# A change to a kernel

A Trainium2 kernel in raw Bass. Each change is traced through the code before it is run; then its result is given, and at the end why.

## The inputs

From the reference program:

~~~python
kernel_name = 'mk_gnn_preln_d2_gnn_r8_3ab9ff'
~~~

The reference program's inputs, by name, type and shape:

~~~text
x: float32 [12500, 64]
src: int32 [400000]
dst: int32 [400000]
edge_attr_64: float32 [400000, 64]
edge_weight: float32 [400000]
L0_gnn_W: float32 [64, 64]
L0_gnn_b: float32 [64]
L1_gnn_global_attr: float32 [512, 64]
L1_gnn_W1: float32 [192, 64]
L1_gnn_b1: float32 [64]
L1_gnn_W2: float32 [64, 64]
L1_gnn_b2: float32 [64]
L1_gnn_W3: float32 [64, 64]
L1_gnn_b3: float32 [64]
L1_gnn_g1: float32 [64]
L1_gnn_bt1: float32 [64]
L1_gnn_g2: float32 [64]
L1_gnn_bt2: float32 [64]
L1_gnn_g3: float32 [64]
L1_gnn_bt3: float32 [64]
~~~

## The kernel

This version passes the check below. Parts that the changes do not touch are left out, as marked.

~~~python
import concourse.bass as bass
from concourse import mybir
from contextlib import ExitStack
N = 12500
E = 400000
D = 64
P = 128
B = -(-N // P)
LAST = N - (B - 1) * P
NPAD = B * P
W = D + 1
T = 25
TT = E // P
CS = TT // T
ST = 5
KS = T // ST
KB = ST * B
UB = 5
# ... lines 19 to 25 stand in the diff
HC = HV * HT
TG = 17
CA = 61
# ... lines 29 to 33 left out
KEY = SPAN * B
KH = KEY // 2
RA = TA * SPAN
# ... lines 37 to 43 stand in the diff
NU = -(-E // UNIT)
NL = 27
LR = 6
PPC = 9
NP = 2 * NL * PPC + LR
PR = 6
ON_ACT = (1, 4, 6, 9, 11, 14, 16)
MADE = [sum((j in ON_ACT) == (n in ON_ACT) for j in range(1, n + 1)) for n in range(2 * PPC + 1)]
NG = 7
GB = B // NG
# ... lines 54 to 65 left out
def gnn_kernel(nc, x, src, dst, ea, ew, w0, b0, gattr, w1, b1, w2, b2, w3, b3, g1, bt1, g2, bt2, g3, bt3, out):
    f32, bf16, f16, i32 = mybir.dt.float32, mybir.dt.bfloat16, mybir.dt.float16, mybir.dt.int32
    ALU, ACT, AX = mybir.AluOpType, mybir.ActivationFunctionType, mybir.AxisListType
    ds = bass.ds
# ... lines 70 to 84 left out
    with ctx:
        def sb(name, shape, dt=f32):
            return ctx.enter_context(nc.sbuf_tensor(name, shape, dt))
        def sem(name):
            return ctx.enter_context(nc.semaphore(name))
        VT = sb("VT", [P, (B + 1) * P])
        AT = sb("AT", [P, (B + 1) * P])
        Hs = sb("Hs", [P, B * D])
        S1 = sb("S1", [P, HP // 2 + 1 + UB * T * W])
# ... lines 94 to 97 left out
        DB = (HU + HV) * HG // 2
        dst_all = AT[0:CA, DB:DB + P * TG].bitcast(i32)
        dst_rest = AT[0:NB, DB + P * TG:DB + P * TG + P * TA].bitcast(i32)
        EB = HP // 2 + 1
        hi_b = S1[:, 0:EB].bitcast(bf16)[:, 0:HP]
        src_i = S1[:, EB + 3 * T * W:EB + 3 * T * W + TT].bitcast(i32)
        es = S1[:, EB:EB + UB * T * W].rearrange("p (q t w) -> p q t w", q=UB, t=T)
# ... lines 105 to 107 left out
        ld = S1[:, LB:LB + LR * UT * W].rearrange("p (q t w) -> p q t w", q=LR, t=UT)
        poh = Hs[:, 0:PR * UNIT].rearrange("p (q n) -> p q n", q=PR)
        xgat = S1[:, 0:T * D]
# ... lines 111 to 117 stand in the diff
        hi_i = VT[:, DB:DB + TT].bitcast(i32)
        v_b = VT[:, DB + TT:DB + TT + HP // 2 + 1].bitcast(bf16)[:, 0:HP]
        zrow = VT[0:NU * P - E // UT, 12100:12100 + UT * W]
        orow = VT[0:1, 11000:11000 + (B + 1) * ST]
        c1 = VT[0:B, 0:NP]
        c2 = VT[0:B, 1000:1000 + NP]
        Rl = AT[:, 0:COLS]
        sq_s = AT[:, COLS:2 * COLS]
        o_rows = VT[:, 0:2 * GC].rearrange("p (q n) -> p q n", q=2)
# ... lines 127 to 129 left out
        hg1, xc1, sq1, hT1 = pair_bufs(VT[:, 3200:3200 + 8 * GC])
        hg2, xc2, sq2, hT2 = pair_bufs(S1[:, 0:8 * GC])
        csum = sb("csum", [HR, HV * ST])
        sel_u = sb("sel_u", [HR, HU])
        row_u = sb("row_u", [P, 2])
        cntT = sb("cntT", [HV * ST, HU])
        tot_u = sb("tot_u", [HU, 2])
        off_u = sb("off_u", [HU, HV * ST])
        pick = sb("pick", [HU, HU, 2])
        nrow = sb("nrow", [1, B])
# ... lines 140 to 150 stand in the diff
        gew = sb("gew", [P, 2, T])
        drel = sb("drel", [P, T])
        prel = sb("prel", [P, 2, UT])
        iota_i = sb("iota_i", [P, P], i32)
        iota_f = sb("iota_f", [P, P])
        iota_b = sb("iota_b", [P, P], bf16)
        mod_i = sb("mod_i", [P, P], i32)
        pid_i = sb("pid_i", [P, 1], i32)
        pid_f = sb("pid_f", [P, 1])
        pmod_i = sb("pmod_i", [P, 1], i32)
        pmod_f = sb("pmod_f", [P, 1])
        ident = sb("ident", [P, P])
# ... lines 163 to 169 stand in the diff
        stf = sb("stf", [B, 8])
        bases2 = sb("bases2", [P, NP])
        beta_i = sb("beta_i", [1, NP], i32)
        tau_i = sb("tau_i", [1, NP], i32)
        mm_i = sb("mm_i", [P, 2], i32)
        mm_f = sb("mm_f", [P, 2])
        tmm_i = sb("tmm_i", [NB, 2, TA], i32)
        tmm_f = sb("tmm_f", [NB, 2, TA])
        bmm_i = sb("bmm_i", [NB, 2], i32)
# ... lines 179 to 181 left out
        base_w = sb("base_w", [P, 2], i32)
        bases = sb("bases", [P, 2 * RB])
        bases_i = sb("bases_i", [1, 2 * RB], i32)
# ... lines 185 to 210 left out
        iotak_i = S1[:, EB:EB + KEY].bitcast(i32)
        iotar_i = S1[:, EB + 700:EB + 700 + KB].bitcast(i32)
        iotap_i = S1[:, EB + 1200:EB + 1200 + NP].bitcast(i32)
        node_i = S1[:, EB + 1700:EB + 1700 + B].bitcast(i32)
        tio_i = S1[0:TB, EB + 1800:EB + 1800 + RA].bitcast(i32)
        slot_i = S1[:, EB + 2000:EB + 2000 + RA].bitcast(i32)
        slot_f = S1[:, EB + 2200:EB + 2200 + RA]
        slot_m = S1[:, EB + 2400:EB + 2400 + RA]
        mod_f = S1[:, EB + 2600:EB + 2600 + P]
        rt_i = S1[:, EB + 2800:EB + 2800 + 2 * HR].rearrange("p (k n) -> p k n", k=2).bitcast(i32)
# ... lines 221 to 228 stand in the diff
        gcol = sb("gcol", [D, 1])
        brow = sb("brow", [P, D])
# ... lines 231 to 244 left out
        rank_ps = [bank(4, KB), bank(7, KB)]
# ... lines 246 to 258 left out
        row_ps = bank(4, (B + 1) * ST, 2)
# ... lines 260 to 288 left out
        s_rb = sem("row_bases_product")
        s_ou = sem("row_offsets_ready")
# ... lines 291 to 304 stand in the diff
        s_col = sem("payload_column_ready")
        s_es = [sem(f"edge_rows_loaded_{q}") for q in range(UB)]
        s_sc = [sem(f"edge_rows_scattered_{q}") for q in range(UB)]
# ... lines 308 to 350 left out
        s_rc = sem("reciprocals_ready")
# ... lines 352 to 374 left out
        s_b1 = sem("first_bias_ready")
        s_y = sem("normed_ready")
# ... lines 377 to 383 stand in the diff
            def load_rows(c, q):
                sp.dma_start(src_c[:, q, :], src_v[:, ds(c * T, T)]).then_inc(s_es[q], 16)
                sp.dma_start(es[:, q, :, 0:D],
                             ea_v[:, ds(c * T * D, T * D)].rearrange("p (t d) -> p t d", d=D)).then_inc(s_es[q], 16)
            def load_x(to):
                sp.dma_start(to[:, 0:(B - 1) * D].rearrange("p (b d) -> p b d", d=D),
                             x[0:(B - 1) * P, :].rearrange("(b p) d -> p b d", p=P)).then_inc(s_in, 16)
                sp.dma_start(to[0:LAST, (B - 1) * D:B * D], x[(B - 1) * P:N, :]).then_inc(s_in, 16)
            def load_batches(g, b, nb):
                sp.wait_ge(s_ak, g)
                for n in range(3):
                    a = tile_v[n][ds(b * TA, nb * TA), :]
                    sp.dma_start(arow_i[0:nb * TA, n, :], a.bitcast(i32) if n == 2 else a).then_inc(s_al, 16)
            def load_chunk(c, q):
                for to, a in zip((gsrc_i, gdst_i, gew), chunk_of):
                    sp.dma_start(to[:, q, 0:TG], a[ds(c * P, P), :]).then_inc(s_gm[q], 16)
            def refill(c, q, rounds):
                sp.wait_ge(s_sc[q], 16 * T * rounds)
# ... lines 402 to 417 left out
            sp.dma_start(brow[:, :], b0.rearrange("(o d) -> o d", o=1).broadcast_to([P, D])).then_inc(s_w, 16)
            load_chunk(0, 0)
            load_chunk(1, 1)
            for n in range(3):
                a = tile_v[n][0:TA, :]
                sp.dma_start(arow_i[0:TA, n, :], a.bitcast(i32) if n == 2 else a).then_inc(s_al, 16)
# ... lines 424 to 429 left out
            for i in range(NG):
# ... lines 431 to 435 left out
                if i == 1:
# ... lines 437 to 441 left out
                    with nc.allow_non_contiguous_dma(reason="one row for all partitions"):
                        sp.dma_start(bases[:, :], base_d.rearrange("(o c) f -> o (c f)", o=1).broadcast_to([P, 2 * RB])).then_inc(s_bl, 16)
# ... lines 444 to 452 left out
            for q in range(UB):
                sp.wait_ge(s_sc[q], 16 * T * (NI + 2))
            def load_unit(p, q):
                r = sp.value_load(tau_i[0:1, ds(p, 1)], min_val=0, max_val=(NU - 1) * P)
                sp.dma_start(ld[:, q, :, :].rearrange("p t w -> p (t w)"), units_v[ds(r, P), :]).then_inc(s_ld[q], 16)
# ... lines 458 to 472 left out
            def load_reciprocals(h):
                with nc.allow_non_contiguous_dma(reason="one row for 64 partitions"):
                    sp.dma_start(Hs[0:D, :], rec_d[:, h * COLS:(h + 1) * COLS].broadcast_to([D, COLS])).then_inc(s_rl, 16)
            for c in range(2 * NL + 2, CA):
                next_chunk(c, c % 2)
                if c == 2 * NL + 3:
                    sp.wait_ge(s_vt, 1)
                    sp.dma_start(cnt_d, VT[D:W, 0:NPAD]).then_inc(s_cs, 16)
                    sp.wait_ge(s_cs, 16)
                    sp.dma_start(cnt_s[:, :], cnt_d.rearrange("o (p f) -> (o p) f", p=P)).then_inc(s_cl, 16)
                if c == 2 * NL + 4:
                    sp.wait_ge(s_rc, 1)
# ... lines 485 to 494 left out
            with sp.If(extra > 0), sp.Fori(0, extra) as i:
                sp.wait_ge(s_fok, i + 1)
                for to, a in zip((gsrc_i, gdst_i, gew), all_v):
                    sp.dma_start(to[:, 0, :], a[ds(i * P, P), :]).then_inc(s_fl, 16)
# ... lines 499 to 504 left out
            sp.dma_start(out[(B - 1) * P:N, :], o_rows[0:LAST, (NG - 1) % 2, GC - D:GC]).then_inc(s_out[(NG - 1) % 2], 16)
# ... lines 506 to 508 left out
        def _(pool):
# ... lines 510 to 521 left out
            def scatter(c, q):
                pool.wait_ge(s_pos, c + 1)
                pool.wait_ge(s_col, c + 1)
                pool.sem_inc(s_pace, 1)
                for t in range(T):
                    pool.indirect_dma_start(
                        out=sorted_d, out_offset=bass.IndirectOffsetOnAxis(ap=sidx[:, q, t:t + 1], axis=0),
                        in_=es[:, q, t, :], in_offset=None).then_inc(s_sc[q], 16)
# ... lines 530 to 536 left out
                        in_offset=bass.IndirectOffsetOnAxis(ap=gsrc_i[:, q, t:t + 1], axis=0)).then_inc(s_g[q], 16)
            with pool.Fori(0, NI + 2) as i:
                for q in range(UB):
                    scatter(UB * i + q, q)
            pool.wait_ge(s_sc[0], 16 * T * (NI + 2))
            pool.wait_ge(s_sc[1], 16 * T * (NI + 2))
            pool.wait_ge(s_Ho[0], 16 * 4)
            pool.wait_ge(s_Ho[1], 16 * 3)
            with pool.Fori(0, CA // 2) as i:
                gather(2 * i, 0, i + 1)
                gather(2 * i + 1, 1, i + 1)
            gather(CA - 1, 0, CA // 2 + 1)
            pool.wait_ge(s_wa, CA + 2)
            extra = pool.value_load(nf_i[0:1, 0:1], min_val=0, max_val=CS)
            with pool.If(extra > 0), pool.Fori(0, extra) as i:
                pool.wait_ge(s_fl, 48 * i + 48)
                pool.sem_inc(s_pace, 1)
                for t in range(T):
# ... lines 555 to 558 left out
        def _(act):
            act.wait_ge(s_const, 1)
            def column(c, q, rounds):
                act.wait_ge(s_es[q], 32 * rounds)
                nc.scalar.activation(es[:, q, :, D], src_c[:, q, :], ACT.Identity, bias=ones[:, 0:1]).then_inc(s_col, 1)
# ... lines 564 to 566 left out
            def deviation(n, q):
                act.wait_ge(s_var, n + 1)
                nc.scalar.activation(ln_r[:, q, :], ln_v[:, q, :], ACT.Sqrt, bias=eps_t[:, :], scale=1.0 / D).then_inc(s_std, 1)
# ... lines 570 to 584 stand in the diff
                    column(UB + i - 1, i - 1, 2)
            def tile_weights(b, k):
                for h in range(2):
                    act.wait_ge(s_ap, 2 * (TA * b + k) + h + 5)
                    nc.scalar.copy(A_out[:, h * (B // 2):(h + 1) * (B // 2), k * SPAN:(k + 1) * SPAN],
                                   A_ps[(2 * k + h) % 3].rearrange("p (h d) -> p h d", d=SPAN)).then_inc(s_ke, 1)
            def batch_rows(b):
                act.wait_ge(s_Hd, b + 1)
                nc.scalar.copy(MT_sb[:, :], MT_all).then_inc(s_MT, 1)
            def batch_columns(b):
                act.wait_ge(s_Mp, b + 1)
                nc.scalar.copy(M_sb[0:RA, :], M_ps).then_inc(s_Ms, 1)
            def tiles(b, before):
                batch_rows(before)
                for k in range(TA):
                    tile_weights(b, k)
                    if k == 2:
                        batch_columns(before)
            for k in range(TA):
                tile_weights(0, k)
# ... lines 605 to 610 stand in the diff
            def weigh(c, q, rounds):
                act.wait_ge(s_gm[q], 48 * rounds)
                act.wait_ge(s_g[q], 16 * TG * rounds)
                for t in range(TG):
                    rows = gat[:, q, t * D:(t + 1) * D]
                    last = nc.scalar.activation(rows, rows, ACT.Copy, scale=gew[:, q, t:t + 1])
                last.then_inc(s_mw, 1)
            def pair(p, j, rounds):
                q = j % LR
                act.wait_ge(s_ld[q], 16 * rounds)
                nc.scalar.activation(nprel[:, MADE[j] % 2, :], ld[:, q, :, D], ACT.Identity, bias=bases2[:, ds(p, 1)], scale=-1.0)
# ... lines 622 to 627 left out
                nc.scalar.activation(poh[:, j % PR, :], poh[:, j % PR, :], ACT.Relu, bias=ones[:, 0:1],
                                     scale=-1.0).then_inc(s_oha, 1)
# ... lines 630 to 655 left out
            for n in range(3):
                if n:
                    act.wait_ge(s_wr, n)
                    for i in range(NG):
                        for h in range(2):
                            act.wait_ge(s_z, 2 * NG * n + 2 * i + h + 1)
# ... lines 662 to 664 left out
                nc.scalar.activation(sq_s[:, 0:COLS - BAD], Rl[:, 0:COLS - BAD], ACT.Square, bias=st[:, 2:3],
                                     accum_out=st[:, 3:4])
                nc.scalar.activation(sq_s[0:D, COLS - BAD:COLS], Rl[0:D, COLS - BAD:COLS], ACT.Square,
                                     bias=st[0:D, 2:3], accum_out=st[0:D, 4:5]).then_inc(s_dev, 1)
                act.wait_ge(s_vs, n + 1)
                nc.scalar.activation(st[:, 7:8], st[:, 6:7], ACT.Sqrt, bias=eps_t[:, :], scale=1.0 / N).then_inc(s_sd, 1)
        @block.vector
        def _(dve):
            V = nc.vector
            def fence():
                V.drain()
# ... lines 676 to 680 left out
            V.memset(Wo[:, :], 0.0)
            V.memset(st[:, :], 0.0)
            V.memset(base_f[:, :], 0.0)
# ... lines 684 to 691 stand in the diff
            V.tensor_copy(iota_b[:, :], iota_i[:, :])
            V.tensor_copy(iota_r[:, :], iotar_i)
            V.tensor_copy(iota_k[:, :], iotak_i)
# ... lines 695 to 698 left out
            V.memset(hi_b[:, TT:HP], -1.0)
            V.memset(v_b[:, TT:HP], -1.0)
            V.tensor_copy(node_f[:, :], node_i)
            V.tensor_copy(pid_f[:, :], pid_i[:, :])
            V.tensor_copy(slot_f, slot_i)
            V.tensor_single_scalar(mod_i[:, :], iota_i[:, :], D - 1, ALU.bitwise_and)
            V.tensor_single_scalar(pmod_i[:, :], pid_i[:, :], D - 1, ALU.bitwise_and)
            V.tensor_scalar(pj_i[:, :], pid_i[:, :], 57, None, ALU.mult)
            fence()
            V.tensor_single_scalar(pj_i[:, :], pj_i[:, :], 10, ALU.arith_shift_right)
# ... lines 709 to 711 left out
            V.scalar_tensor_tensor(out=pj_f[:, 1:2], in0=pj_f[:, 0:1], scalar=-float(TA), in1=pid_f[:, :],
                                   op0=ALU.mult, op1=ALU.add)
            V.tensor_scalar(batch_of[:, :], iota_f[0:TB, 0:BI], pj_f[0:TB, 0:1], None, ALU.is_equal)
            fence()
            V.tensor_copy(mod_f, mod_i[:, :])
            V.tensor_copy(pmod_f[:, :], pmod_i[:, :])
# ... lines 718 to 724 stand in the diff
            V.tensor_copy(pick[:, :, :], ident[0:HU, 0:HU].unsqueeze(2).broadcast_to([HU, HU, 2]))
            V.tensor_tensor(rt_f, rt_f, slot_m[:, 0:HR].unsqueeze(1).broadcast_to([P, 2, HR]), ALU.mult)
            fence()
            V.tensor_reduce(row_u[:, :], rt_f, AX.X, ALU.add)
            fence()
            V.tensor_scalar(cmask, ct_i[0:HR, :], row_u[0:HR, 1:2], None, ALU.is_equal)
            V.tensor_scalar(sel_u[:, :], iota_f[0:HR, 1:HU + 1], row_u[0:HR, 0:1], None, ALU.is_equal)
# ... lines 732 to 738 stand in the diff
            V.tensor_reduce(slot_of[:, :], slot_m, AX.X, ALU.add)
            V.drain().then_inc(s_const, 1)
# ... lines 741 to 743 left out
            V.drain().then_inc(s_wp, 2)
            V.drain().then_inc(s_wa, 2)
# ... lines 746 to 778 stand in the diff
            fence()
            V.tensor_copy(v_b[:, 0:TT], v_i)
            V.drain().then_inc(s_vb, 1)
            dve.wait_ge(s_hb, 1)
            for i in range(HS):
                t0, t1 = i * HG, min(HP, (i + 1) * HG)
                n = (t1 - t0) // HT
                hi_g = hi_b[:, t0:t1].rearrange("p (g t) -> p g t", t=HT)
                v_g = v_b[:, t0:t1].rearrange("p (g t) -> p g t", t=HT)
                if i >= 2:
                    dve.wait_ge(s_hp, i - 1)
                for u in range(1, HU):
                    V.tensor_scalar(hots_u[i % 2][:, 0:n, u, :], hi_g, HV * u - 0.5, None, ALU.is_ge)
# ... lines 792 to 798 stand in the diff
            V.tensor_reduce(csum[:, :].rearrange("p (v s) -> p v s", s=ST),
                            cmul.rearrange("p (v r s) -> p v s r", v=HV, s=ST), AX.X, ALU.add).then_inc(s_cs2, 1)
# ... lines 801 to 804 left out
            dve.wait_ge(s_rb, 1)
            V.tensor_copy(tot_u[:, 1:2], rb_ps)
# ... lines 807 to 827 stand in the diff
            V.tensor_reduce(mm_i[0:CA, 1:2], dst_all, AX.X, ALU.max)
            V.tensor_reduce(tmm_i[:, 0, :], tiles_b, AX.X, ALU.min)
# ... lines 830 to 837 left out
            V.tensor_tensor(tmm_f[:, 1, :], tmm_f[:, 1, :], tmm_f[:, 0, :], ALU.subtract)
            V.tensor_copy(base_f[0:CA, 0:1], mm_f[0:CA, 0:1])
            V.tensor_tensor(mm_f[0:CA, 1:2], mm_f[0:CA, 1:2], mm_f[0:CA, 0:1], ALU.subtract)
# ... lines 841 to 854 left out
            def mean_and_centre(xg, xc):
# ... lines 856 to 859 left out
                V.tensor_tensor(by_block(xc), by_block(xg), ln_m[:, :].unsqueeze(2).broadcast_to([P, GB, D]),
                                ALU.subtract).then_inc(s_xc, 1)
            def normalise(n, q, xc, sq, hg):
                dve.wait_ge(s_sq, n + 1)
                V.tensor_reduce(ln_v[:, q, :], by_block(sq), AX.X, ALU.add).then_inc(s_var, 1)
# ... lines 865 to 867 left out
                V.scalar_tensor_tensor(out=by_block(hg), in0=by_block(xc), scalar=0.0,
                                       in1=ln_q[:, :].unsqueeze(2).broadcast_to([P, GB, D]),
                                       op0=ALU.max, op1=ALU.mult).then_inc(s_h, 1)
            def table_rows(i):
                dve.wait_ge(s_Hp, i + 1)
                V.tensor_tensor(by_block(Hs[:, i * GC:(i + 1) * GC]), by_block(V_all),
                                brow[:, :].unsqueeze(1).broadcast_to([P, GB, D]), ALU.add).then_inc(s_Hs, 1)
            dve.wait_ge(s_in, 32)
            dve.wait_ge(s_w, 16 * 33)
            mean_and_centre(X1[:, 0:GC], xc1[:, 0, :])
# ... lines 878 to 885 stand in the diff
            table_rows(NG - 1)
            starts = orow[:, :].rearrange("p (b s) -> p b s", s=ST)[:, :, 0]
            V.tensor_tensor(nrow[:, :], starts[:, 1:B + 1], starts[:, 0:B], ALU.subtract).then_inc(s_nr, 1)
# ... lines 889 to 893 left out
            V.tensor_tensor(stf[:, 1:2], stf[:, 0:1], nbk[:, :], ALU.add)
            V.tensor_scalar(stf[:, 2:3], nbk[:, :], 0.5, None, ALU.is_gt)
            fence()
            V.tensor_scalar(sti[:, 1:2], stf[:, 1:2], 1.0, None, ALU.subtract)
            fence()
            V.tensor_single_scalar(sti[:, 2:3], sti[:, 0:1], UNIT - 1, ALU.bitwise_and)
            V.tensor_single_scalar(sti[:, 1:2], sti[:, 1:2], 10, ALU.arith_shift_right)
# ... lines 901 to 931 left out
            V.tensor_tensor(bias[:, 0:1], small_ps[:, 1:2], vecs[:, 0:1], ALU.add).then_inc(s_b1, 1)
# ... lines 933 to 936 left out
            def keys(g, nt):
# ... lines 938 to 959 left out
                V.tensor_tensor(arow[0:nt, 3, :], arow[0:nt, 3, :], arow[0:nt, 4, :], ALU.subtract).then_inc(s_ak, 1)
            def columns(g, b, nb):
                dve.wait_ge(s_at, g + 1)
                V.tensor_copy(acol[:, :].rearrange("p (n t) -> p n t", t=TB)[:, :, 0:nb * TA], aT_ps[:, 0:2, 0:nb * TA])
                V.tensor_scalar(rown[0:RA, 0:nb], ab_ps[:, 0:nb], slot_of[0:RA, :], None, ALU.add)
                fence()
                V.tensor_tensor(rown[0:RA, 0:nb], rown[0:RA, 0:nb],
                                bases[0:RA, :].rearrange("p (c f) -> p f c", f=2)[:, 1, ds(b, nb)], ALU.subtract)
                fence()
            def add_batch(b):
                to = dve.value_load(bases_i[0:1, ds(2 * b + 1, 1)], min_val=0, max_val=N - 1)
                dve.wait_ge(s_aw, b + 1)
                a = AT[0:D, ds(to, P)]
                V.tensor_tensor(a, a, aw_ps, ALU.add)
            def tiles(b, j, before=None):
                for k in range(TA):
                    t = j * TA + k
                    dve.wait_ge(s_ap, 2 * (TA * b + k) + 2)
                    V.tensor_scalar(khot[:, k % 2, :], iota_k[:, :], acol[:, t:t + 1], None, ALU.is_equal)
                    V.scalar_tensor_tensor(out=wlo[:, k % 2, :, :], in0=iota_b[:, :].unsqueeze(1).broadcast_to([P, 3, P]),
                                           scalar=acol[:, TB + t:TB + t + 1], in1=aT_ps[:, 2:5, t:t + 1].broadcast_to([P, 3, P]),
                                           op0=ALU.is_equal, op1=ALU.mult).then_inc(s_kh, 1)
                    if k == 9:
                        if before is not None:
                            add_batch(before)
                        V.tensor_scalar(roh[0:RA, :], iota_f[0:RA, :], rown[0:RA, j:j + 1], None, ALU.is_equal).then_inc(s_ro, 1)
            keys(0, TA)
            columns(0, 0, 1)
# ... lines 988 to 1002 stand in the diff
            V.memset(VT[0:W, :], 0.0)
            V.tensor_copy(iota_ps, iota_i[:, :])
            fence()
            def chunk(c, q, rounds):
# ... lines 1007 to 1009 left out
                V.tensor_scalar(drel[:, 0:TG], drel[:, 0:TG], bases[:, ds(2 * c, 1)], outs[:, :], ALU.subtract, ALU.add)
                fence()
                dve.wait_ge(s_wp, c + 2)
                V.tensor_tensor(S_oh.rearrange("p (t i) -> p t i", i=P),
                                iota_ps.unsqueeze(1).broadcast_to([P, TG, P]),
                                drel[:, 0:TG].unsqueeze(2).broadcast_to([P, TG, P]), ALU.is_equal).then_inc(s_S, 1)
            def add_chunk(c):
                to = dve.value_load(bases_i[0:1, ds(2 * c, 1)], min_val=0, max_val=N - 1)
# ... lines 1018 to 1021 left out
            def add_chunk_odd(c):
                to = dve.value_load(bases_i[0:1, ds(2 * c, 1)], min_val=0, max_val=N - 1)
# ... lines 1024 to 1027 left out
            def pair(p, j, rounds):
# ... lines 1029 to 1032 left out
                V.tensor_tensor(poh[:, j % PR, :].rearrange("p (t i) -> p t i", i=P),
                                iota_ps.unsqueeze(1).broadcast_to([P, UT, P]),
                                prel[:, MADE[j] % 2, :].unsqueeze(2).broadcast_to([P, UT, P]), ALU.is_equal).then_inc(s_oh, 1)
            def add_pair(p, j):
                to = dve.value_load(beta_i[0:1, ds(p, 1)], min_val=0, max_val=NPAD)
# ... lines 1038 to 1041 left out
            for q in range(UB):
                dve.wait_ge(s_sc[q], 16 * T * (NI + 2))
# ... lines 1044 to 1061 left out
            for c in range(2 * NL + 1, CA):
                (add_chunk_odd if c % 2 == 0 else add_chunk)(c - 1)
                chunk(c, c % 2, c // 2 + 1)
                if c == 2 * NL + 2:
# ... lines 1066 to 1070 left out
                    V.tensor_tensor(cnt_s[:, :], cnt_s[:, :], node_f[:, :], ALU.mult).then_inc(s_rc, 1)
                if c in (2 * NL + 4, 2 * NL + 6):
# ... lines 1073 to 1075 left out
                    V.tensor_tensor(v, v, Hs[0:D, :], ALU.mult).then_inc(s_ve, 1)
# ... lines 1077 to 1082 left out
            with dve.If(extra > 0), dve.Fori(0, extra) as i:
                dve.wait_ge(s_fl, 48 * i + 48)
                dve.wait_ge(s_fd, 16 * T * i + 16 * T)
# ... lines 1086 to 1089 left out
                with dve.Fori(0, B) as j:
                    dve.wait_ge(s_fm, i * B + j + 1)
                    V.tensor_tensor(Sx.rearrange("p (t i) -> p t i", i=P), iota_f[:, :].unsqueeze(1).broadcast_to([P, T, P]),
                                    drel[:, :].unsqueeze(2).broadcast_to([P, T, P]), ALU.is_equal).then_inc(s_fs, 1)
# ... lines 1094 to 1108 left out
            for i in range(NG):
                if i + 1 < NG:
                    centre(i + 1, (i + 1) % 2)
                if i >= 2:
                    dve.wait_ge(s_hTp, NG + i - 1)
                normalise(NG + i, i % 2, xc2[:, i % 2, :], sq2[:, i % 2, :], hg2[:, i % 2, :])
            for n in range(3):
                dve.wait_ge(s_r, 2 * NG * (n + 1))
                V.memset(Rl[D:P, COLS - BAD:COLS], 0.0)
                fence()
                V.tensor_reduce(st[:, 0:1], Rl, AX.X, ALU.add).then_inc(s_sum, 1)
                dve.wait_ge(s_tot, n + 1)
                V.tensor_scalar(st[:, 1:2], small_ps[:, 2:3], 1.0 / N, None, ALU.mult)
                V.tensor_scalar(st[:, 2:3], small_ps[:, 2:3], -1.0 / N, None, ALU.mult).then_inc(s_mean, 1)
                dve.wait_ge(s_dev, n + 1)
                V.tensor_tensor(st[:, 5:6], st[:, 3:4], st[:, 4:5], ALU.add).then_inc(s_vp, 1)
# ... lines 1125 to 1133 left out
                V.tensor_tensor(st[:, 11:12], vecs[:, 6 + n:7 + n], st[:, 10:11], ALU.subtract).then_inc(s_bn, 1)
                if n < 2:
                    V.tensor_scalar(Ws[:, :], Wd[:, 3 + n, :], st[:, 9:10], None, ALU.mult)
                    dve.wait_ge(s_bp, n + 1)
                    V.tensor_tensor(bias[:, n + 1:n + 2], small_ps[:, 4:5], vecs[:, n + 1:n + 2], ALU.add).then_inc(s_wr, 1)
            fence()
            for i in range(NG):
                V.tensor_scalar(hg2[:, i % 2, :], Rl[:, i * GC:(i + 1) * GC], st[:, 9:10], st[:, 11:12],
                                ALU.mult, ALU.add).then_inc(s_y, 1)
# ... lines 1143 to 1145 left out
                V.tensor_tensor(o_rows[:, i % 2, :], X2[:, i * GC:(i + 1) * GC], T_all, ALU.add).then_inc(s_o, 1)
        @block.tensor
        def _(pe):
            mm = nc.tensor.matmul
            pe.wait_ge(s_const, 1)
            def transpose_h(hg):
                for j in range(GP):
                    last = nc.tensor.transpose(T_ps[j], hg[:, j * P:(j + 1) * P], ident[:, :])
                return last
            def table_product(i):
                pe.wait_ge(s_h, i + 1)
                transpose_h(hg1[:, i % 2, :]).then_inc(s_hTp, 1)
                pe.wait_ge(s_hTs, i + 1)
                pe.wait_ge(s_Hs, i + 1)
# ... lines 1160 to 1176 stand in the diff
                for g in range(groups):
                    last = mm(cnt_ps, hots_u[i % 2][:, g, :, :].rearrange("p k t -> p (k t)"),
                              hots_v[i % 2][:, g, :, :].rearrange("p k t -> p (k t)"),
                              start=(i == 0 and g == 0), stop=(i == HS - 1 and g == groups - 1))
                last.then_inc(s_hp, 1)
            pe.wait_ge(s_cs2, 1)
            mm(cntT_ps, csum[:, :], sel_u[:, :], start=True, stop=True).then_inc(s_ct, 1)
            pe.wait_ge(s_ctT, 1)
            mm(ex_ps, cntT[:, :], before[0:HV * ST, 0:HV * ST], start=True, stop=True)
            mm(tot_ps, cntT[:, :], ones[0:HV * ST, 0:1], start=True, stop=True).then_inc(s_ex, 1)
            pe.wait_ge(s_tu, 1)
            mm(rb_ps, before[0:HU, 0:HU], tot_u[:, 0:1], start=True, stop=True).then_inc(s_rb, 1)
            pe.wait_ge(s_ou, 1)
            for u in range(HU):
                w = min(HV * ST, (B + 1) * ST - u * HV * ST)
# ... lines 1192 to 1204 stand in the diff
            mm(st_ps[:, 1:2], nrow[:, :], ones[0:1, 0:1], start=True, stop=True).then_inc(s_st, 1)
            pe.wait_ge(s_cn, 1)
            mm(cum_ps, before[0:B, 0:B], stf[:, 3:4], start=True, stop=True).then_inc(s_cu, 1)
            pe.wait_ge(s_cc, 1)
            mm(beta_ps, ones[0:B, :], c1, start=True, stop=True)
            mm(dup_ps, ones[0:B, :], c2, start=True, stop=True).then_inc(s_bp2, 1)
            pe.wait_ge(s_nw, 1)
            mm(small_ps[:, 6:7], ones[:, :], badf[:, 3:4], start=True, stop=True)
            mm(small_ps[:, 1:2], w1c[:, :], gcol[:, :], start=True, stop=True).then_inc(s_cum, 1)
            def transposed(g, nb):
                nt = nb * TA
                pe.wait_ge(s_ak, g + 1)
                mm(ab_ps[:, 0:nb], tile_of[0:nt, :], abatch[0:nt, 0:nb], start=True, stop=True)
                for n in range(5):
                    last = nc.tensor.transpose(aT_ps[:, n, 0:nt], arow[0:nt, n, :], ident[0:nt, 0:nt])
                last.then_inc(s_at, 1)
            def batch_columns(b):
                pe.wait_ge(s_MT, b + 1)
                mm(M_ps, MT_sb[:, :], fold[:, 0:D], start=True, stop=True).then_inc(s_Mp, 1)
            def batch_sum(b):
# ... lines 1225 to 1231 stand in the diff
                        pe.wait_ge(s_ke, 2 * (TA * b + k) + h + 1)
                        for n in range(3):
                            last = mm(A_ps[(2 * k + h) % 3], wlo[:, k % 2, n, :], khot[:, k % 2, h * KH:(h + 1) * KH],
                                      start=(n == 0), stop=(n == 2))
                        last.then_inc(s_ap, 1)
                    if before is not None and k == 1:
# ... lines 1238 to 1243 stand in the diff
                for h in range(h0, h1):
# ... lines 1245 to 1266 stand in the diff
            def window(c, q):
                pe.wait_ge(s_S, c + 1)
                pe.wait_ge(s_mw, c + 1)
                pe.wait_ge(s_wa, c + 1)
                for t in range(TG):
                    last = mm(win_ps[q], gat[:, q, t * D:(t + 1) * D], S_oh[:, t * P:(t + 1) * P],
                              start=(t == 0), stop=(t == TG - 1))
                last.then_inc(s_wp, 1)
            def pair(p, j, made):
                pe.wait_ge(s_oha if j in ON_ACT else s_oh, made)
                pe.wait_ge(s_pa, p + 4)
                for t in range(UT):
                    last = mm(pair_ps[j % 2], ld[:, j % LR, t, :], poh[:, j % PR, t * P:(t + 1) * P],
                              start=(t == 0), stop=(t == UT - 1))
                last.then_inc(s_pp, 1)
# ... lines 1282 to 1293 left out
            with pe.If(extra > 0), pe.Fori(0, extra) as i:
                with pe.Fori(0, B) as j:
                    pe.wait_ge(s_fs, i * B + j + 1)
                    for t in range(T):
                        last = mm(f_ps, xgat[:, t * D:(t + 1) * D], Sx[:, t * P:(t + 1) * P], start=(t == 0), stop=(t == T - 1))
                    last.then_inc(s_fm, 1)
            pe.wait_ge(s_rest, 1)
            def node_sums(i):
                for b in range(GB):
                    last = nc.tensor.transpose(V_all[:, b * D:(b + 1) * D], AT[0:D, (i * GB + b) * P:(i * GB + b + 1) * P],
                                               ident[0:D, 0:D])
                last.then_inc(s_at2, 1)
            def first_layer(i):
                if i + 1 < NG:
                    pe.wait_ge(s_xc, NG + i + 1)
                    node_sums(i + 1)
                pe.wait_ge(s_h, NG + i + 1)
                transpose_h(hg2[:, i % 2, :]).then_inc(s_hTp, 1)
                pe.wait_ge(s_hTs, NG + i + 1)
                ve = VT[0:D, i * GB * P:(i + 1) * GB * P].rearrange("p (j q n) -> p j q n", q=2, n=P)
                for h, (j0, j1) in enumerate(((0, H0 // P), (H0 // P, GP))):
# ... lines 1315 to 1319 left out
                    mm(z, Wo[:, :], ve[:, j0:j1, 1, :], start=False, stop=True).then_inc(s_z, 1)
# ... lines 1321 to 1324 left out
            for n in range(3):
                if n:
                    pe.wait_ge(s_wr, n)
                    for i in range(NG):
                        for h in range(2):
                            pe.wait_ge(s_r, 2 * NG * n + 2 * i + h - 1)
                            mm(Z_ps[h], Ws[:, :], Rl[:, i * GC + h * H0:i * GC + H0 + h * H1], start=True, stop=True).then_inc(s_z, 1)
                pe.wait_ge(s_sum, n + 1)
                mm(small_ps[:, 2:3], fold[:, :], st[:, 0:1], start=True, stop=True).then_inc(s_tot, 1)
                pe.wait_ge(s_vp, n + 1)
                mm(small_ps[:, 3:4], fold[:, :], st[:, 5:6], start=True, stop=True).then_inc(s_vtot, 1)
                if n < 2:
                    pe.wait_ge(s_bn, n + 1)
                    mm(small_ps[:, 4:5], Wd[:, 3 + n, :], st[:, 11:12], start=True, stop=True).then_inc(s_bp, 1)
# ... lines 1339 to 1358 left out
~~~

## The check

Each version is built for the chip and then run in the instruction-level simulator with its race detector on. The run must end, and the outputs must be finite and agree with the reference within bounds. A version can fail by a data race, a semaphore race, a deadlock, NaN or inf, wrong values, a read of memory that it has not written, or a refusal by the build. The simulator fills memory that was never written with NaN and refuses most reads of bytes that still belong to an earlier tile. The race detector takes semaphore waits and drains, with what follows from them, as order. Queue order serves between TensorE's matmuls and transposes, except in the row-tile case below; on another engine it does not order a compute instruction's write after an earlier compute instruction's read, whatever the distance. It also counts as data races, when nothing orders them, two engines on one PSUM bank and 32-partition quadrant, reads included; two matmuls from different row tiles of one tiling mode into one bank and quadrant; and two Pool instructions in which different Q7 cores both read or both write the same 16 partitions, the cores being counted from each operand's start partition. A wait on an engine's compute instruction covers its earlier compute instructions. Most reads of SBUF or PSUM bytes last written under another tensor's name are refused, padding included.

## Change 1, to the kernel above

~~~diff
--- before.py
+++ after.py
@@ -19,7 +19,7 @@
 HU = 7
 HV = 16
 HT = 15
-HP = -(-TT // HT) * HT
+HP = -(-(TT + T) // HT) * HT
 HG = 42 * HT
 HS = -(-HP // HG)
 HR = HU * HT
@@ -37,7 +37,6 @@
 BI = 5
 NI = CS // UB - 2
 TB = BI * TA
-NR = UB * KS
 RB = max(CA, NB)
 UNIT = 1024
 UT = UNIT // P
@@ -111,7 +110,6 @@
         Sx = S1[:, T * D:T * D + T * P]
         iotap_f = AT[0:B, 11726:11726 + NP]
         cmask = AT[0:HR, 12230:12230 + HC]
-        dig_f = VT[0:2, DB:DB + 2 * KB].rearrange("p (k n) -> p k n", k=2)
         hots_u = [a[:, 0:HU * HG // 2].bitcast(bf16).rearrange("p (g k t) -> p g k t", k=HU, t=HT) for a in (VT, AT)]
         hots_v = [a[:, HU * HG // 2:DB].bitcast(bf16).rearrange("p (g k t) -> p g k t", k=HV, t=HT) for a in (VT, AT)]
         v_i = AT[:, DB:DB + TT].bitcast(i32)
@@ -140,11 +138,9 @@
         src_c = sb("src_c", [P, UB, T], i32)
         sidx = sb("sidx", [P, UB, T], i32)
         pos_f = sb("pos_f", [P, 2, T])
-        O = sb("O", [P, 3, KB], f16)
-        seen = sb("seen", [P, KB], f16)
-        digits = sb("digits", [2, KB], f16)
-        digit_w = sb("digit_w", [2, P], f16)
-        Xr = sb("Xr", [P, 2, KB])
+        O = sb("O", [P, KS, KB], f16)
+        starts_r = sb("starts_r", [P, KB])
+        Xr = sb("Xr", [P, KB])
         iota_r = sb("iota_r", [P, KB], f16)
         gsrc_i = sb("gsrc_i", [P, 2, T], i32)
         gdst_i = sb("gdst_i", [P, 2, T], i32)
@@ -163,7 +159,7 @@
         fold = sb("fold", [P, P])
         before = sb("before", [P, P])
         before_h = sb("before_h", [P, P], f16)
-        ones_h = sb("ones_h", [P, P], f16)
+        last_row = sb("last_row", [P, P])
         ones = sb("ones", [P, P])
         nbk = sb("nbk", [B, 1])
         sti = sb("sti", [B, 3], i32)
@@ -221,8 +217,6 @@
         rt_f = S1[:, EB + 3050:EB + 3050 + 2 * HR].rearrange("p (k n) -> p k n", k=2)
         ct_i = S1[:, EB + 3300:EB + 3300 + HC].bitcast(i32)
         cmul = VT[0:HR, DB + 1000:DB + 1000 + HC]
-        dig_i = Xr[0:2, 0, :].bitcast(i32)
-        dig_h = Xr[0:2, 1, :].bitcast(i32)
         Wd = sb("Wd", [P, 5, P])
         Wo = sb("Wo", [D, P])
         w1c = sb("w1c", [D, P])
@@ -291,14 +285,16 @@
         s_nr = sem("bucket_counts_ready")
         s_st = sem("bucket_starts_product")
         s_ob = sem("offsets_broadcast")
-        s_dig = sem("offset_digits_ready")
+        s_dig = sem("first_starts_ready")
         s_cn = sem("pair_counts_ready")
         s_cu = sem("pair_counts_summed")
         s_cc = sem("pair_masks_ready")
         s_bp2 = sem("pair_tables_product")
         s_pt = sem("pair_tables_ready")
         s_O = sem("bucket_one_hots_ready")
-        s_L = sem("ranks_product")
+        s_L = sem("chunk_starts_product")
+        s_R = sem("chunk_ends_ready")
+        s_rc = sem("next_starts_in_sbuf")
         s_X = sem("ranks_taken")
         s_pos = sem("positions_ready")
         s_pace = sem("pool_passed_a_wait")
@@ -377,7 +373,7 @@
         s_yT = sem("normed_transposed")
         s_o = sem("out_rows_ready")
         s_out = [sem("out_stored_even"), sem("out_stored_odd")]
-        cuts = [2 * KS + (2 * NR - 2 * KS) * i // NG for i in range(NG + 1)]
+        cuts = [2 + (2 * UB - 2) * i // NG for i in range(NG + 1)]
         block = ctx.enter_context(nc.Block())
         @block.sync
         def _(sp):
@@ -570,15 +566,25 @@
             def transposed_h(n, hT):
                 act.wait_ge(s_hTp, n + 1)
                 nc.scalar.copy(hT, T_all).then_inc(s_hTs, 1)
+            def next_starts(m):
+                act.wait_ge(s_R, m + 1)
+                nc.scalar.copy(starts_r[:, :], rank_ps[KS % 2]).then_inc(s_rc, 1)
             act.wait_ge(s_hi, 1)
             nc.scalar.copy(hi_b[:, 0:TT], hi_i).then_inc(s_hb, 1)
-            for q in range(UB):
+            column(0, 0, 1)
+            column(1, 1, 1)
+            next_starts(0)
+            column(2, 2, 1)
+            next_starts(1)
+            for q in range(3, UB):
                 column(q, q, 1)
             square(0, xc1[:, 0, :], sq1[:, 0, :])
             for i in range(NG):
                 if i + 1 < NG:
                     q = (i + 1) % 2
                     square(i + 1, xc1[:, q, :], sq1[:, q, :])
+                for m in range(cuts[i], cuts[i + 1]):
+                    next_starts(m)
                 deviation(i, i % 2)
                 transposed_h(i, hT1[:, 0, :])
                 if 0 < i <= UB:
@@ -605,6 +611,7 @@
             with act.Fori(0, NI) as i:
                 for j in range(BI):
                     column(UB * i + 2 * UB + j, j, i + 3)
+                    next_starts(UB * i + 2 * UB + j)
                     tiles(BI * i + j + 1, BI * i + j)
             batch_rows(NB - 1)
             batch_columns(NB - 1)
@@ -684,8 +691,6 @@
             V.memset(badf[:, :], 0.0)
             V.memset(eps_t[:, :], EPS)
             V.memset(ones[:, :], 1.0)
-            V.memset(ones_h[:, :], 1.0)
-            V.memset(seen[:, :], 0.0)
             V.drain().then_inc(s_zero, 1)
             dve.wait_ge(s_iota, 1)
             V.tensor_copy(iota_f[:, :], iota_i[:, :])
@@ -718,7 +723,7 @@
             V.tensor_scalar(ident[:, :], iota_f[:, :], pid_f[:, :], None, ALU.is_equal)
             V.tensor_scalar(before[:, :], iota_f[:, :], pid_f[:, :], None, ALU.is_gt)
             V.tensor_scalar(before_h[:, :], iota_f[:, :], pid_f[:, :], None, ALU.is_gt)
-            V.tensor_scalar(digit_w[:, :], ones[0:2, :], pid_f[0:2, :], None, ALU.mult)
+            V.tensor_scalar(last_row[:, :], ones[:, :], pid_f[:, :], float(P - 1), ALU.mult, ALU.is_equal)
             V.tensor_scalar(tile_of[:, :], tio_i, pj_f[0:TB, 1:2], None, ALU.is_equal)
             V.tensor_scalar(slot_m, iota_f[:, 0:RA], pid_f[:, :], None, ALU.is_equal)
             fence()
@@ -732,7 +737,6 @@
             fence()
             V.scalar_tensor_tensor(out=sel_u[:, :], in0=iota_f[0:HR, 0:HU], scalar=row_u[0:HR, 0:1], in1=sel_u[:, :],
                                    op0=ALU.is_equal, op1=ALU.subtract)
-            V.tensor_scalar(digit_w[:, :], digit_w[:, :], -2047.0, 2048.0, ALU.mult, ALU.add)
             V.tensor_scalar(fold[:, :], mod_f, pmod_f[:, :], None, ALU.is_equal)
             V.tensor_tensor(slot_m, slot_m, slot_f, ALU.mult)
             fence()
@@ -746,33 +750,32 @@
             V.drain().then_inc(s_pa, 5)
             V.drain().then_inc(s_fok, 1)
             V.drain().then_inc(s_fm, 1)
-            def turn(n):
-                return 2 if n % NR == NR - 1 else n % NR % 2
-            def one_hots(k, n):
-                V.tensor_tensor(O[:, turn(n), :].rearrange("p (b s) -> p b s", s=ST),
-                                iota_r[:, :].rearrange("p (b s) -> p b s", s=ST),
-                                hi_b[:, ds(k * ST, ST)].unsqueeze(1).broadcast_to([P, B, ST]),
-                                ALU.is_equal).then_inc(s_O, 1)
-            def rank(k, n, q, last=False, freed=None):
-                j = n % KS
-                fence()
-                dve.wait_ge(s_L, k + 1)
-                if not last:
-                    V.tensor_tensor(seen[:, :], seen[:, :], O[:, turn(n), :], ALU.add)
-                    one_hots(k + 1, n + 1)
-                hot = O[:, turn(n), :].rearrange("p (b s) -> p s b", s=ST)
-                ranks_of = rank_ps[n % NR % 2].rearrange("p (b s) -> p s b", s=ST)
-                at = pos_f[:, n // KS % 2, :]
-                for s in range(ST):
-                    done = V.tensor_tensor_reduce(out=Xr[:, n % NR % 2, s * B:(s + 1) * B], in0=hot[:, s, :], in1=ranks_of[:, s, :],
-                                                  scale=1.0, scalar=0.0, op0=ALU.mult, op1=ALU.add,
-                                                  accum_out=at[:, j * ST + s:j * ST + s + 1])
-                done.then_inc(s_X, 1)
-                if j == KS - 1:
+            def one_hots(m):
+                for k in range(KS):
+                    V.tensor_tensor(O[:, k, :].rearrange("p (b s) -> p b s", s=ST),
+                                    iota_r[:, :].rearrange("p (b s) -> p b s", s=ST),
+                                    hi_b[:, ds(m * T + k * ST, ST)].unsqueeze(1).broadcast_to([P, B, ST]),
+                                    ALU.is_equal).then_inc(s_O, 1)
+            def ranks(m, q, n, freed=None):
+                dve.wait_ge(s_L, m + 1)
+                at = pos_f[:, n, :]
+                for k in range(KS):
+                    up = V.tensor_tensor(rank_ps[(k + 1) % 2], rank_ps[k % 2], O[:, k, :], ALU.add)
+                    if k == KS - 1:
+                        up.then_inc(s_R, 1)
+                    hot = O[:, k, :].rearrange("p (b s) -> p s b", s=ST)
+                    ranks_of = rank_ps[k % 2].rearrange("p (b s) -> p s b", s=ST)
+                    for s in range(ST):
+                        done = V.tensor_tensor_reduce(out=Xr[:, s * B:(s + 1) * B], in0=hot[:, s, :], in1=ranks_of[:, s, :],
+                                                      scale=1.0, scalar=0.0, op0=ALU.mult, op1=ALU.add,
+                                                      accum_out=at[:, k * ST + s:k * ST + s + 1])
+                    if k == KS - 1:
+                        done.then_inc(s_X, 1)
                     fence()
-                    if freed is not None:
-                        dve.wait_ge(s_sc[q], freed)
-                    V.tensor_copy(sidx[:, q, :], at).then_inc(s_pos, 1)
+                if freed is not None:
+                    dve.wait_ge(s_sc[q], freed)
+                V.tensor_copy(sidx[:, q, :], at).then_inc(s_pos, 1)
+                one_hots(m + 1)
             dve.wait_ge(s_src, 16)
             V.tensor_single_scalar(hi_i, src_i, 7, ALU.arith_shift_right).then_inc(s_hi, 1)
             V.tensor_scalar(v_i, src_i, 7, HV - 1, ALU.arith_shift_right, ALU.bitwise_and)
@@ -792,7 +795,7 @@
                 for v in range(HV):
                     last = V.tensor_scalar(hots_v[i % 2][:, 0:n, v, :], v_g, float(v), None, ALU.is_equal)
                 last.then_inc(s_hot, 1)
-            one_hots(0, 0)
+            one_hots(0)
             dve.wait_ge(s_hp, HS)
             V.tensor_tensor(cmul, cnt_ps, cmask, ALU.mult)
             fence()
@@ -807,21 +810,10 @@
             fence()
             V.tensor_scalar(off_u[:, :], ex_ps, tot_u[:, 1:2], None, ALU.add).then_inc(s_ou, 1)
             dve.wait_ge(s_ob, 1)
-            V.tensor_copy(dig_i, row_ps[:, 0:KB])
-            V.tensor_copy(orow[:, :], row_ps[0:1, :])
-            fence()
-            V.tensor_single_scalar(dig_h, dig_i, 11, ALU.arith_shift_right)
-            V.tensor_single_scalar(dig_i, dig_i, 2047, ALU.bitwise_and)
-            fence()
-            V.tensor_copy(dig_f[:, 1, :], dig_h)
-            V.tensor_copy(dig_f[:, 0, :], dig_i)
-            fence()
-            V.tensor_tensor(dig_f[:, 0, :], dig_f[:, 0, :], dig_f[:, 1, :], ALU.subtract)
-            fence()
-            V.scalar_tensor_tensor(out=digits[:, :], in0=dig_f[:, 0, :], scalar=pid_f[0:2, :], in1=dig_f[:, 1, :],
-                                   op0=ALU.mult, op1=ALU.add).then_inc(s_dig, 1)
-            for n in range(2 * KS):
-                rank(n, n, n // KS)
+            V.tensor_copy(starts_r[0:1, :], row_ps[0:1, 0:KB])
+            V.tensor_copy(orow[:, :], row_ps[0:1, :]).then_inc(s_dig, 1)
+            for m in range(2):
+                ranks(m, m, m)
             dve.wait_ge(s_da, 48)
             tiles_b = dst_rest.rearrange("b (t e) -> b t e", e=P)
             V.tensor_reduce(mm_i[0:CA, 0:1], dst_all, AX.X, ALU.min)
@@ -878,8 +870,8 @@
             for i in range(NG):
                 if i + 1 < NG:
                     mean_and_centre(X1[:, (i + 1) * GC:(i + 2) * GC], xc1[:, (i + 1) % 2, :])
-                for n in range(cuts[i], cuts[i + 1]):
-                    rank(n, n % NR, n % NR // KS, freed=16 * T if n >= NR else None)
+                for m in range(cuts[i], cuts[i + 1]):
+                    ranks(m, m % UB, m % 2, freed=16 * T if m >= UB else None)
                 normalise(i, i % 2, xc1[:, i % 2, :], sq1[:, i % 2, :], hg1[:, i % 2, :])
                 if i:
                     table_rows(i - 1)
@@ -988,15 +980,13 @@
             tiles(0, 0)
             keys(1, TB)
             with dve.Fori(0, NI) as i:
-                k = NR * i + 2 * NR
                 for j in range(BI):
                     b = BI * i + j + 1
                     if j == 2:
                         keys(i + 2, TB)
-                    for n in range(KS * j, KS * (j + 1)):
-                        rank(k + n, n, n // KS, freed=16 * T * i + 32 * T)
-                        if n == 0:
-                            columns(i + 1, b, BI)
+                    ranks(UB * i + 2 * UB + j, j, j % 2, freed=16 * T * i + 32 * T)
+                    if j == 0:
+                        columns(i + 1, b, BI)
                     tiles(b, j, b - 1)
             add_batch(NB - 1)
             dve.wait_ge(s_Hd, NB)
@@ -1160,17 +1150,17 @@
                 for j in range(GP):
                     last = mm(V_ps[j], hT1[:, 0, j * P:(j + 1) * P], Wd[:, 0, :], start=True, stop=True)
                 last.then_inc(s_Hp, 1)
-            def turn(n):
-                return 2 if n % NR == NR - 1 else n % NR % 2
-            def rank_product(k, n):
-                to = rank_ps[n % NR % 2]
-                pe.wait_ge(s_O, k + 1)
-                mm(to, digit_w[:, :], digits[:, :], start=True, stop=False)
-                mm(to, ones_h[:, :], seen[:, :], start=False, stop=False)
-                mm(to, before_h[:, :], O[:, turn(n), :], start=False, stop=True).then_inc(s_L, 1)
-            def rank(k, n):
-                pe.wait_ge(s_X, k + (n % NR == NR - 1))
-                rank_product(k + 1, n + 1)
+            def starts_product(m, first=False):
+                pe.wait_ge(s_O, KS * m + KS)
+                if first:
+                    mm(rank_ps[0], ones[0:1, :], starts_r[0:1, :], start=True, stop=False)
+                else:
+                    pe.wait_ge(s_X, m)
+                    pe.wait_ge(s_rc, m)
+                    mm(rank_ps[0], last_row[:, :], starts_r[:, :], start=True, stop=False)
+                for k in range(KS):
+                    last = mm(rank_ps[0], before_h[:, :], O[:, k, :], start=False, stop=(k == KS - 1))
+                last.then_inc(s_L, 1)
             for i in range(HS):
                 pe.wait_ge(s_hot, i + 1)
                 groups = (min(HP, (i + 1) * HG) - i * HG) // HT
@@ -1192,13 +1182,13 @@
                 last = mm(row_ps[:, u * HV * ST:u * HV * ST + w], pick[:, u, :], off_u[:, 0:w], start=True, stop=True)
             last.then_inc(s_ob, 1)
             pe.wait_ge(s_dig, 1)
-            rank_product(0, 0)
-            for n in range(2 * KS):
-                rank(n, n)
+            starts_product(0, first=True)
+            for m in range(2):
+                starts_product(m + 1)
             pe.wait_ge(s_w, 16 * 33)
             for i in range(NG):
-                for n in range(cuts[i], cuts[i + 1]):
-                    rank(n, n % NR)
+                for m in range(cuts[i], cuts[i + 1]):
+                    starts_product(m + 1)
                 table_product(i)
             pe.wait_ge(s_nr, 1)
             mm(st_ps[:, 0:1], orow[:, :].rearrange("p (b s) -> p b s", s=ST)[:, 0:B, 0], ones[0:1, 0:1], start=True, stop=True)
@@ -1225,7 +1215,7 @@
                 pe.wait_ge(s_ro, b + 1)
                 pe.wait_ge(s_Ms, b + 1)
                 mm(aw_ps, M_sb[0:RA, :], roh[0:RA, :], start=True, stop=True).then_inc(s_aw, 1)
-            def tiles(b, before=None):
+            def tiles(b, before=None, chunk=None):
                 for k in range(TA):
                     pe.wait_ge(s_kh, TA * b + k + 1)
                     for h in range(2):
@@ -1238,6 +1228,8 @@
                         batch_columns(before)
                     if before is not None and k == 5:
                         batch_sum(before)
+                    if chunk is not None and k == 8:
+                        starts_product(chunk)
             def batch_rows(b, h0, h1):
                 if h0 == 0:
                     pe.wait_ge(s_ke, 2 * TA * b + 2 * TA + 3)
@@ -1245,22 +1237,16 @@
                     last = mm(MT_ps[h % 2], Hs[:, h * D:(h + 1) * D], A[:, h * RA:(h + 1) * RA], start=(h < 2), stop=(h >= B - 2))
                 if h1 == B:
                     last.then_inc(s_Hd, 1)
-            def rows_and_ranks(b, k, n0, group=None):
-                at = [B * j // (KS + 1) for j in range(KS + 2)]
-                for j in range(KS):
-                    batch_rows(b, at[j], at[j + 1])
-                    if j == 0 and group is not None:
-                        transposed(group, BI)
-                    rank(k + n0 + j, n0 + j)
-                batch_rows(b, at[KS], B)
             transposed(0, 1)
             tiles(0)
             with pe.Fori(0, NI) as i:
-                k = NR * i + 2 * NR
                 for j in range(BI):
                     b = BI * i + j
-                    rows_and_ranks(b, k, KS * j, i + 1 if j == 0 else None)
-                    tiles(b + 1, b)
+                    batch_rows(b, 0, B // 7)
+                    if j == 0:
+                        transposed(i + 1, BI)
+                    batch_rows(b, B // 7, B)
+                    tiles(b + 1, b, UB * i + 2 * UB + j + 1)
             batch_rows(NB - 1, 0, B)
             batch_columns(NB - 1)
             batch_sum(NB - 1)
~~~

### Trace

1. Hunks, in order.
- HP goes from 3135 to 3150; NR and `dig_f` go.
- O becomes [P,5,490]; `seen`, `digits`, `digit_w` and `ones_h` go; `starts_r` and `last_row` come; Xr is one slot.
- Semaphores: `s_dig` and `s_L` get new labels; `s_R` and `s_rc` are added.
- `cuts` now counts chunks.
- ACT gains `next_starts`, in the opening, the NG loop and the NI loop.
- DVE: `one_hots(m)` builds 5 hots, and `ranks` steps between banks 4 and 7.
- PE: `starts_product` replaces `rank_product`, placed at k == 8 of `tiles`.

2. Constants. TT=3125, T=25, KS=5, KB=490, CS=125, NI=23. HP=3150=5*630, so HS=5. EB=1576. The S1 edge area has 8125 columns, and `src_i` ends at 4875+3125=8000 of it. `v_b` ends at 7245+3125+1576=11946, below zrow at 12100. The last `one_hots(125)` reads hi_b[3125:3150], which `V.memset(hi_b[:, TT:HP], -1.0)` fills. That is why HP grew.

3. Space per partition: O +1960, seen -980, digits -980, digit_w -256, Xr -1960, starts_r +1960, ones_h -256, last_row +512, and S1 +32. The net growth is about 32 bytes, which is negligible.

4. Is the rank arithmetic right? For m=0, PE puts the starts from row 0 plus `before_h` times all five hots into `rank_ps[0]`. DVE k=0 writes bank 7 = bank 4 + O[0], then reduces O[0] against bank 4. After the fence, k=1 writes bank 4 from bank 7. At k=4 `up` lands in bank 7, and ACT copies `rank_ps[KS % 2]`, also bank 7. Row 127 there holds the starts plus the whole chunk. `last_row` is ones*pid == 127, so it selects that row, and the next product broadcasts it. Each of these DVE instructions has one PSUM tensor input, and `up` writes fp32 to PSUM, which the Trainium skill's PSUM page allows.

5. Does ACT reading bank 7 meet DVE? After `up.then_inc(s_R, 1)` the remaining reductions read bank 4. The next DVE write to bank 7 follows `dve.wait_ge(s_L, m + 1)`, and PE increments that only after `pe.wait_ge(s_rc, m)`, so ACT's copy is done. Bank 4 is rewritten by PE only after `s_X`. No collision here.

6. Is O safe? `one_hots(m+1)` follows the fence at k=4 for DVE's reads, and `s_L` covers PE's reads. PE waits 5m+5, which matches five increments per chunk. `pos_f[:, 0]` is used by j=4 and then j=0 of the next trip. The sidx copy precedes the one-hots, whose `s_O` PE waits for before `s_L`, so its read is ordered before the next write.

7. Is starts_r safe? The first product reads row 0 only, written before `s_dig`. ACT's overwrite follows `s_R`, which follows `s_L`, which follows PE's read. ACT fills all 128 rows before PE reads them all. `row_ps` shares bank 4; its two DVE copies precede `s_dig`.

8. Can this deadlock? cuts = 2,3,4,5,6,7,8,10, so chunks 2..9 run there on all three engines. PE enters the NI loop having issued product 10, and DVE's i=0, j=0 takes `ranks(10)`. ACT runs `next_starts(10)` before its tile copies. PE issues product 11 at k=8 of the tiles that DVE begins after `ranks(10)`. The last is i=22, j=4: ranks 124, product 125, `s_rc` needed at 125, with ACT giving m=0..124, exactly 125. In the opening, `next_starts(0)` and `(1)` come before column 3, and DVE's first two chunks pass no `freed`. No cycle shows.

9. Is each new name unique? The diff adds `s_rc = sem("next_starts_in_sbuf")` beside `s_R`. Further down the unchanged code has `s_rc = sem("reciprocals_ready")`. Both lines are in the same function body, before the Block functions run. The later assignment rebinds the name, so every use of `s_rc` in the ACT, PE, DVE and SP bodies means the reciprocals semaphore. The label string makes no difference to this.

10. What follows for PE? ACT's increments and PE's waits both use that semaphore. DVE's own increment, `V.tensor_tensor(cnt_s[:, :], cnt_s[:, :], node_f[:, :], ALU.mult).then_inc(s_rc, 1)`, comes at c == 56, after all 125 of ACT's. PE's counts therefore still hold, and this side is sound.

11. What follows for SP? At c == 58 it does `sp.wait_ge(s_rc, 1)`. The count reached 1 at `next_starts(0)` and is 125 here, so the wait passes at once and orders nothing against DVE's reciprocal work. Before it, at c == 57, SP issued `sp.dma_start(cnt_s[:, :], ...)` with `s_cl`, and no printed SP line waits for that load. The lines after the wait are left out, but `rec_d` is later read by `load_reciprocals`, so the guarded use is the trip of `cnt_s` to DRAM.

12. Does another wait close it? SP's `next_chunk` can rest on progress of windows up to about chunk 56, yet DVE issues the `cnt_s` multiply after `chunk(56)` has released `s_S`, so the window can end without it. The DMA page says two DMAs are not ordered by their queue; only a completion semaphore orders them. The load into `cnt_s`, DVE's in-place multiply and SP's read then have no order among them.

13. Is it a semaphore race instead? ACT's increments are ordered before DVE's through PE's waits and PE's increments of `s_L` and, for the last of them, `s_ap`, so value 1 is always ACT's first increment and value 126 is DVE's. The wait is met unambiguously, only by the wrong event. What remains unordered is the memory access.

14. Weighing. The rank pipeline itself closes. The one fault is the rebound `s_rc`, which empties SP's wait before it stores the reciprocals on every schedule. Stale values would follow too, but the race detector should report the unordered `cnt_s` accesses first. The forecast is a data race.

Verdict before the run: it fails with a data race (chance of passing: 4 in 100).

### Result

The version failed with a data race.

~~~text
RaceCondition: Single-core race (core 0)
WRITE(S1) without proper synchronization with prior op READ(S1) which is DVE instruction #12709, but this WRITE is only synchronized with DVE instructions through #12708. The current op is SDMA packets on SWDGE queue 0 (qPoolDynamic) engines 0,1,2,3,4,5,6,7,8,9,10,11,12,13,14,15 (#3149 on engine 0).
Prior Instruction I-5431 : DVE TensorTensor out=[dt.float16@O_set:[[2450, 128], [1, 490]]] in=[dt.float16@iota_r_set:[[490, 128], [1, 490]], dt.bfloat16@S1_set:R[DVE_tmp_5436][[19402, 128], [0, 98], [1, 5]]] op=AluOpType.is_equal  update:S[bucket_one_hots_ready]++1
Current Instruction I-1381 :  PL DMACopy out=[dt.float32@S1_set+1536:[[9701, 128], [1, 64]]] in=[dt.float32@h_tab_set:[[64, 12544], [1, 64]], dt.int32@gsrc_i_set+32:[[50, 128], [1, 1]], R[Pool_last_index_1379]] queue=qPoolDynamic mode=Copy oob_is_err=True cce_op=AluOpType.bypass single_packet=False ant_dge_precooked=False  update:S[gathered_odd]+=16
~~~

## Trying a fix

The message pairs a Pool gather with DVE #12709, a read of `S1` by `one_hots`. The gather writes floats 1536 to 1599 for `gathered_odd`: slot 1, t = 7, since 1088 + 7*64 = 1536 and 25 + 7 = 32 in `gsrc_i`. `one_hots(125)` reads `hi_b` from element 3125, which is float 1562, so they overlap. `scatter(124)` waits for `s_pos` 125, which covers the last `sidx` copy, evidently #12708. The change put `one_hots(m + 1)` after that copy; the old `rank` built the next hots before it. A repair can put that read before the last `s_pos` increment. Moving the call above the copy does so on every chunk without another wait, and PE's counts stay. Steps 9 to 12 also found a real second fault, not yet reached: `s_rc` is bound twice. The new semaphore needs its own name at its three uses.

~~~diff
--- before.py
+++ after.py
@@ -295,5 +295,5 @@
         s_L = sem("chunk_starts_product")
         s_R = sem("chunk_ends_ready")
-        s_rc = sem("next_starts_in_sbuf")
+        s_next_starts = sem("next_starts_in_sbuf")
         s_X = sem("ranks_taken")
         s_pos = sem("positions_ready")
@@ -569,5 +569,5 @@
             def next_starts(m):
                 act.wait_ge(s_R, m + 1)
-                nc.scalar.copy(starts_r[:, :], rank_ps[KS % 2]).then_inc(s_rc, 1)
+                nc.scalar.copy(starts_r[:, :], rank_ps[KS % 2]).then_inc(s_next_starts, 1)
             act.wait_ge(s_hi, 1)
             nc.scalar.copy(hi_b[:, 0:TT], hi_i).then_inc(s_hb, 1)
@@ -773,8 +773,8 @@
                         done.then_inc(s_X, 1)
                     fence()
+                one_hots(m + 1)
                 if freed is not None:
                     dve.wait_ge(s_sc[q], freed)
                 V.tensor_copy(sidx[:, q, :], at).then_inc(s_pos, 1)
-                one_hots(m + 1)
             dve.wait_ge(s_src, 16)
             V.tensor_single_scalar(hi_i, src_i, 7, ALU.arith_shift_right).then_inc(s_hi, 1)
@@ -1157,5 +1157,5 @@
                 else:
                     pe.wait_ge(s_X, m)
-                    pe.wait_ge(s_rc, m)
+                    pe.wait_ge(s_next_starts, m)
                     mm(rank_ps[0], last_row[:, :], starts_r[:, :], start=True, stop=False)
                 for k in range(KS):
~~~

Pool's wait for `s_pos` 125 now covers all five reads of `one_hots(125)`, and SP's wait for `s_rc` again means the reciprocals. No count or byte changes. The copy now follows the hots, so its read of `pos_f` needs another order before the slot is rewritten: the fences of the intervening chunk give it, and at j = 4 to j = 0 the `s_kh` and `s_ap` exchange in `tiles`. Left-out users of banks 4 and 7 remain the risk. Chance of passing: 80 in 100.

The patched version passed the check.

The run confirms that the patch passes the check, though not on a chip; the rename was not tested alone. The patch cures the S1 race by real order. The `sidx` copy now follows the five one-hots. A wait for the last `s_O` in Pool before the gathers would be another place for the order. "at its three uses" should read one declaration and two uses.

## Why change 1 failed

The rule that decides the case, from the check: a wait on a DVE compute instruction covers it and earlier compute instructions, none later. Before the change, `rank` issued the next one-hots ahead of the signalling copy, so the look-ahead into the pad was covered by Pool's wait although no wait in Pool named it.

On a chip the two accesses are equally unordered, but the values look dead. They feed only O and product 125, while the last `ranks` call is for m = 124. No printed line uses that product, so likely only the checker objects (not run).

The trace in hindsight. The outcome was reached by a wrong cause: steps 9 to 14 blame `s_rc`, while the message names S1, read by a one-hot and written by a gather.

Step 14, "The rank pipeline itself closes. The one fault is the rebound `s_rc`", is false: the reported race is another one, in the look-ahead read of that pipeline. Its "should report the unordered `cnt_s` accesses first" is also false: the S1 race was reported.

Step 2 had the read of elements 3125 to 3149, but asked only whether they were filled. Step 6 checked O's reuse, not the bytes that `one_hots` reads.

The rebinding in steps 9 and 11 is real in the code; the patched version removes it by naming `s_next_starts`. Whether it alone would race was not run. Step 12 rests on the left-out `next_chunk` and on unseen lines around the reciprocals, so its claim that the load and the multiply have no order is not established: a wait for `s_cl` may stand in DVE's left-out lines.

To carry over. When a change moves work past the instruction whose increment announces that a stage is done, list what the moved work reads, including a look-ahead past the last chunk, and find what holds back the next writer of those bytes. Also check each new semaphore's Python name against later assignments.
